# A change to a kernel

A Trainium2 kernel in raw Bass. Each change is traced through the code before it is run; then its result is given, and at the end why.

## The inputs

From the reference program:

~~~python
kernel_name = 'mk_conv_preact_d1_conv_nchw64_8447ec'
_drawn_inputs = setup_inputs
def setup_inputs(seed: int = 0):
    np.random.seed(seed)
    _w = jnp.asarray
    def _rec_inputs():
        import jax
        import jax.numpy as jnp
        _gk = jax.random.key(seed)
        x = -0.0009438 + 1 * jax.random.normal(jax.random.fold_in(_gk, 1), (2, 64, 96, 96), jnp.float32)
        return x
    x = _rec_inputs()
    def _L0_conv_setup():
        import jax, jax.numpy as jnp
        import numpy as np
        C = 64
        def conv1x1(x, w, b):
            return jnp.einsum('bchw,oc->bohw', x, w) + b[None, :, None, None]
        key = jax.random.key(seed)
        ks = jax.random.split(key, 7)
        B, H, W = (2, 96, 96)
        s = 1.0 / np.sqrt(C)
        return {'frame': jax.random.normal(ks[0], (B, C, H, W), dtype=jnp.float32), 'theta_w': jax.random.uniform(ks[1], (C, C), jnp.float32, -s, s), 'theta_b': jax.random.uniform(ks[2], (C,), jnp.float32, -s, s), 'phi_w': jax.random.uniform(ks[3], (C, C), jnp.float32, -s, s), 'phi_b': jax.random.uniform(ks[4], (C,), jnp.float32, -s, s), 'W_w': jax.random.uniform(ks[5], (C, C), jnp.float32, -s, s), 'W_b': jax.random.uniform(ks[6], (C,), jnp.float32, -s, s)}
    _L0_conv_all = _L0_conv_setup()
    _L0_conv_in = {k: v for k, v in _L0_conv_all.items() if k in ('theta_w', 'theta_b', 'phi_w', 'phi_b', 'W_w', 'W_b', )}
    del _L0_conv_all
    return {
        "x": x,
        "L0_conv_theta_w": _L0_conv_in["theta_w"],
        "L0_conv_theta_b": _L0_conv_in["theta_b"],
        "L0_conv_phi_w": _L0_conv_in["phi_w"],
        "L0_conv_phi_b": _L0_conv_in["phi_b"],
        "L0_conv_W_w": _L0_conv_in["W_w"],
        "L0_conv_W_b": _L0_conv_in["W_b"],
    }
def setup_inputs(seed=0):
    import zlib
    import numpy as np
    out = dict(_drawn_inputs(seed))
    spreads = {}
    factors = {}
    for name, (base, spread) in spreads.items():
        noise = np.random.default_rng([zlib.crc32(name.encode()), seed]).standard_normal(out[name].shape)
        drawn = base * np.exp(spread * noise) if base else spread * noise
        out[name] = jnp.asarray(drawn.astype(out[name].dtype))
    for name, factor in factors.items():
        out[name] = (out[name] * factor).astype(out[name].dtype)
    return out
~~~

## The kernel

This version passes the check below.

~~~python
from contextlib import ExitStack
import concourse.bass as bass
from concourse import mybir
F32 = mybir.dt.float32
I32 = mybir.dt.int32
ACT = mybir.ActivationFunctionType
ALU = mybir.AluOpType
AX = mybir.AxisListType
NORM_GROUPS = 32
NORM_EPS = 1e-5
P = 128
HALF = 512
CHUNK = 2 * HALF
G = 3
RING = 3
SLOTS = 12
LOAD = 3
LOW_LAG = 10
UP_LAG = LOW_LAG + 1
ADD_LAG = UP_LAG + 1
PREPARE = 5
RSQRT_GUESS = 0x5F3759DF
NEWTON_STEPS = 3
def attention_kernel(nc, x, wide_weights, narrow_weights, out):
    B, C, N = x.shape
    NCH = N // CHUNK
    UNITS = NCH * G
    GROUPS = N // (P * G)
    TG = B * GROUPS
    GM = G * P
    SWAP = GROUPS - 1
    LAST = TG * NCH - 1
    TAIL = TG * NCH - LOW_LAG
    assert C * 2 == P and N % CHUNK == 0 and N % GM == 0 and B == 2
    assert UNITS % RING == 0
    with ExitStack() as ctx:
        def sb(name, shape, dt=F32):
            return ctx.enter_context(nc.sbuf_tensor(name, shape, dt))
        def sem(name):
            return ctx.enter_context(nc.semaphore(name))
        probs = sb("probs", [P, SLOTS, G, CHUNK])
        g = sb("g", [P, NCH, HALF])
        acc = sb("acc", [P, NCH, HALF])
        v_scaled = sb("v_scaled", [P, 2, NCH, G, C])
        y = sb("y", [P, 2, G, P])
        v = sb("v", [P, 2, G, C])
        x_group = sb("x_group", [P, 2, GM])
        stage = sb("stage", [P, HALF])
        wide_sb = sb("wide_sb", [P, P + 1])
        norm_mean_sb, W_b = wide_sb[:, 0:P], wide_sb[:, P:P + 1]
        narrow_sb = v_scaled[0:C, 1, :, :, :].rearrange("p j b c -> p (j b c)")[:, 0:3 * P + C + 1]
        phi2_sb, theta2_sb, theta_b_wide = (narrow_sb[:, i * P:(i + 1) * P] for i in range(3))
        W_T_sb, phi_b = narrow_sb[:, 3 * P:3 * P + C], narrow_sb[:, 3 * P + C:3 * P + C + 1]
        made_weights = sb("made_weights", [P, 3 * C + 1])
        A_T, WX_T, v_bias = (made_weights[:, i * C:(i + 1) * C] for i in range(3))
        y_b = made_weights[:, 3 * C:3 * C + 1]
        neg_max = sb("neg_max", [P, 2, UNITS])
        chunk_sum = sb("chunk_sum", [P, 2, UNITS])
        neg_max_all = sb("neg_max_all", [P, G])
        max_diff = sb("max_diff", [P, UNITS])
        correction = sb("correction", [P, UNITS])
        corrected_sum = sb("corrected_sum", [P, UNITS])
        total = sb("total", [P, G])
        inv_total = sb("inv_total", [P, G])
        factor = sb("factor", [P, NCH, G])
        bn = sb("bn", [P, NCH, 6])
        half_stat = sb("half_stat", [P, B, 2])
        mean = sb("mean", [P, B])
        rstd = sb("rstd", [P, B])
        spread = sb("spread", [P, 1])
        second = sb("second", [P, B])
        variance = sb("variance", [P, 1])
        shifted = sb("shifted", [P, 1], I32)
        guess = sb("guess", [P, 1], I32)
        y0 = sb("y0", [P, 1])
        newton = sb("newton", [P, 1])
        root_step = sb("root_step", [P, 1])
        table_load = sb("table_load", [P, 1])
        ring = ctx.enter_context(nc.psum_tensor("ring", [P, RING, CHUNK], F32))
        zbank = ctx.enter_context(nc.psum_tensor("zbank", [P, 2, HALF], F32))
        weights_loaded = sem("weights_loaded")
        x0_loaded = [sem(f"x0_loaded{k}") for k in range(NCH // LOAD)]
        x_group_loaded = [sem(f"x_group_loaded{k}") for k in range(2)]
        stage_loaded = sem("stage_loaded")
        acc_loaded = [sem(f"acc_loaded{j}") for j in range(NCH)]
        out_stored = [sem(f"out_stored{j}") for j in range(NCH)]
        table_ready = sem("table_ready")
        weights_full = sem("weights_full")
        weights_made = sem("weights_made")
        bn_taken = sem("bn_taken")
        half_stat_made = sem("half_stat_made")
        second_made = sem("second_made")
        mean_full = sem("mean_full")
        mean_made = sem("mean_made")
        variance_full = sem("variance_full")
        variance_read = sem("variance_read")
        rstd_made = sem("rstd_made")
        stat_step = sem("stat_step")
        g0_ready = sem("g0_ready")
        g_ready = sem("g_ready")
        group0_ready = sem("group0_ready")
        group_ready = sem("group_ready")
        y_full = sem("y_full")
        v_full = sem("v_full")
        yv_read = sem("yv_read")
        scores_made = sem("scores_made")
        max_taken = sem("max_taken")
        probs_made = sem("probs_made")
        dve_step = sem("dve_step")
        diff_made = sem("diff_made")
        correction_made = sem("correction_made")
        factor_made = sem("factor_made")
        v_made = sem("v_made")
        z_done = sem("z_done")
        added = sem("added")
        x_halves = x.rearrange("b c (j h n) -> b h c j n", h=2, n=HALF)
        out_halves = out.rearrange("b c (j h n) -> b h c j n", h=2, n=HALF)
        V_PIECES = ((0, 1), (1, 3), (3, NCH))
        v_piece_at = {j0: i for i, (j0, _) in enumerate(V_PIECES)}
        LINKS = 4
        def place(c):
            return c // NCH, c % NCH
        def z_place(c):
            if c < TAIL:
                return zbank[:, c % 2, :]
            at = (c - TAIL) % (2 * RING)
            return ring[:, at // 2, at % 2 * HALF:(at % 2 + 1) * HALF]
        def turns(turn):
            for t in range(TG + 1):
                turn(t)
        block = ctx.enter_context(nc.Block())
        @block.sync
        def _(sp):
            for k in range(NCH // LOAD):
                js = slice(k * LOAD, (k + 1) * LOAD)
                sp.dma_start(acc[0:C, js, :], x_halves[0, 0, :, js, :]).then_inc(x0_loaded[k], 16)
            def load_group(batch, t, parity):
                m0 = (t - batch * GROUPS) * GM
                for h in range(2):
                    sp.dma_start(x_group[h * C:(h + 1) * C, parity, :],
                                 x[batch, :, bass.ds(m0, GM)]).then_inc(x_group_loaded[parity], 16)
            load_group(0, 0, 0)
            load_group(0, 1, 1)
            def load_stage(n):
                for h in range(2):
                    sp.dma_start(stage[h * C:(h + 1) * C, :], x_halves[1, h, :, n % NCH, :]
                                 ).then_inc(stage_loaded, 16)
            def store(c):
                group, j = place(c)
                sp.wait_ge(added, c + 1)
                for h in range(2):
                    sp.dma_start(out_halves[group // GROUPS, h, :, j, :],
                                 acc[h * C:(h + 1) * C, j, :]).then_inc(out_stored[j], 16)
            def reload(c):
                j = c % NCH
                sp.wait_ge(out_stored[j], 32)
                for h in range(2):
                    sp.dma_start(acc[h * C:(h + 1) * C, j, :], x_halves[1, h, :, j, :]).then_inc(acc_loaded[j], 16)
            def turn(t):
                if t + 2 < TG:
                    sp.wait_ge(v_full, t + 1)
                    sp.wait_ge(y_full, t + 1)
                    load_group((t + 2) // GROUPS, t + 2, t % 2)
                if t == SWAP - 1:
                    for n in range(NCH + 1):
                        if n:
                            sp.wait_ge(bn_taken, NCH + n)
                        load_stage(n)
                if t == SWAP:
                    for n in range(NCH + 1, 2 * NCH):
                        sp.wait_ge(g_ready, n - 1)
                        load_stage(n)
                for j in range(NCH):
                    if GROUPS <= t < GROUPS + 2:
                        c = NCH * t + j - ADD_LAG
                        if c // NCH == SWAP:
                            store(c)
                        if c >= 1 and (c - 1) // NCH == SWAP:
                            reload(c - 1)
            turns(turn)
            for c in range(LAST - NCH + 1, LAST + 1):
                store(c)
            for j in range(NCH):
                sp.wait_ge(out_stored[j], 32 * B)
        @block.tensor
        def _(pe):
            def scores(t, k):
                j, b = k // G, k % G
                if UNITS * t + k >= RING:
                    pe.wait_ge(probs_made, UNITS * t + k - RING + 1)
                if b == 0:
                    if t % GROUPS == 0:
                        if t == 0 and j == 0:
                            pe.wait_ge(g0_ready, 1)
                        else:
                            pe.wait_ge(g_ready, (NCH if t else 0) + j)
                    if t == 0 and j == 0:
                        pe.wait_ge(yv_read, 2)
                    if j == PREPARE + 1 and t < TG - 1:
                        pe.wait_ge(yv_read, 2 * t + 4)
                    if t == SWAP and j == 1:
                        pe.wait_ge(mean_made, 2)
                    if t == SWAP and j == 2:
                        pe.wait_ge(variance_read, 2)
                for r in range(2):
                    rows = slice(r * C, (r + 1) * C)
                    for half in range(2):
                        last = nc.tensor.matmul(
                            ring[half * C:(half + 1) * C, b, r * HALF:(r + 1) * HALF],
                            y[rows, t % 2, b, half * C:(half + 1) * C], g[rows, j, :], start=True, stop=True)
                last.then_inc(scores_made, 1)
            def second_product(row, c, b, first, final):
                group, j = place(c)
                rows = slice(row * C, (row + 1) * C)
                for h in range(2):
                    last = nc.tensor.matmul(
                        z_place(c)[h * C:(h + 1) * C, :], v_scaled[rows, group % 2, j, b, :],
                        probs[rows, c % SLOTS, b, h * HALF:(h + 1) * HALF], start=first, stop=final)
                return last
            def second_products(t, j, between):
                low, up = NCH * t + j - LOW_LAG, NCH * t + j - UP_LAG
                has_low, has_up = 0 <= low <= LAST, up >= 0
                if has_low:
                    group, at = place(low)
                    if at in v_piece_at:
                        pe.wait_ge(v_made, len(V_PIECES) * group + v_piece_at[at] + 1)
                    if low >= 2 and t < TG:
                        pe.wait_ge(added, low - 1)
                    if t == TG:
                        n = low - TAIL
                        if n < 2 * RING:
                            pe.wait_ge(probs_made, UNITS * TG - RING + n // 2 + 1)
                        else:
                            pe.wait_ge(added, low - 2 * RING + 1)
                for b in range(G):
                    if has_low:
                        last = second_product(0, low, b, b == 0, False)
                    if has_up:
                        if b == 0:
                            pe.wait_ge(z_done, NCH * t + j - LOW_LAG)
                        last = second_product(1, up, b, False, b == G - 1)
                    if b == 0:
                        between()
                last.then_inc(z_done, 1)
            def make_yv(t):
                parity = t % 2
                if t:
                    pe.wait_ge(group_ready, t)
                else:
                    pe.wait_ge(group0_ready, 1)
                lower, upper = x_group[0:C, parity, :], x_group[C:P, parity, :]
                for b in range(G):
                    for half in range(2):
                        m0 = b * P + half * C
                        last_v = nc.tensor.matmul(ring[half * C:(half + 1) * C, 0, b * C:(b + 1) * C],
                                                  lower[:, m0:m0 + C], WX_T[0:C, :], start=True, stop=True)
                        if b == 0:
                            last_y = nc.tensor.matmul(ring[half * C:(half + 1) * C, 0, HALF:HALF + GM],
                                                      A_T[C:P, :], upper, start=True, stop=True)
                last_y.then_inc(y_full, 1)
                last_v.then_inc(v_full, 1)
            def mean_over_group(stat, slot):
                return nc.tensor.matmul(ring[:, slot, 0:1], norm_mean_sb, stat, start=True, stop=True)
            pe.wait_ge(weights_loaded, 32)
            nc.tensor.matmul(ring[:, 0, 0:C], phi2_sb, theta2_sb[:, 0:C], start=True, stop=True)
            nc.tensor.matmul(ring[:, 0, C:2 * C], theta2_sb, W_T_sb, start=True, stop=True)
            nc.tensor.matmul(ring[:, 0, 2 * C:3 * C], theta_b_wide, W_T_sb, start=True, stop=True)
            nc.tensor.matmul(ring[:, 0, 3 * C:3 * C + 1], theta2_sb, phi_b, start=True, stop=True
                             ).then_inc(weights_full, 1)
            pe.wait_ge(half_stat_made, 1)
            mean_over_group(half_stat[:, 0, 0:1], 1).then_inc(mean_full, 1)
            pe.wait_ge(second_made, 1)
            mean_over_group(second[:, 0:1], 2).then_inc(variance_full, 1)
            pe.wait_ge(weights_made, 1)
            make_yv(0)
            def turn(t):
                for j in range(NCH):
                    if t < TG:
                        for k in range(G * j, G * j + G):
                            scores(t, k)
                    def between():
                        if j == PREPARE and t < TG - 1 or t == SWAP and j < 2:
                            pe.wait_ge(probs_made, UNITS * t + G * j + 1)
                        if j == PREPARE and t < TG - 1:
                            make_yv(t + 1)
                        if t == SWAP and j == 0:
                            pe.wait_ge(half_stat_made, 2)
                            mean_over_group(half_stat[:, 1, 0:1], 0).then_inc(mean_full, 1)
                        if t == SWAP and j == 1:
                            pe.wait_ge(second_made, 2)
                            mean_over_group(second[:, 1:2], 0).then_inc(variance_full, 1)
                    if NCH * t + j >= LOW_LAG:
                        second_products(t, j, between)
                    else:
                        between()
            turns(turn)
            for j in range(NCH, NCH + UP_LAG - NCH):
                second_products(TG, j, lambda: None)
        @block.scalar
        def _(act):
            for k in range(NCH // LOAD):
                js = slice(k * LOAD, (k + 1) * LOAD)
                act.dma_start(acc[C:P, js, :], x_halves[0, 1, :, js, :]).then_inc(x0_loaded[k], 16)
            act.wait_ge(table_ready, 1)
            nc.scalar.activation(table_load[:, :], table_load[:, :], ACT.Exp)
            def turn(t):
                if t == TG:
                    return
                for j in range(NCH):
                    if NCH * t + j >= SLOTS:
                        act.wait_ge(z_done, NCH * t + j - SLOTS + UP_LAG - LOW_LAG + 1)
                    for b in range(G):
                        k = G * j + b
                        act.wait_ge(max_taken, UNITS * t + k + 1)
                        nc.scalar.activation(probs[:, (NCH * t + j) % SLOTS, b, :], ring[:, b, :], ACT.Exp,
                                             bias=neg_max[:, t % 2, k:k + 1],
                                             accum_out=chunk_sum[:, t % 2, k:k + 1]).then_inc(probs_made, 1)
                act.wait_ge(diff_made, t + 1)
                nc.scalar.activation(correction[:, :], max_diff[:, :], ACT.Exp).then_inc(correction_made, 1)
            turns(turn)
        @block.vector
        def _(dve):
            stat_steps = [0]
            def stat_link(ins):
                stat_steps[0] += 1
                ins.then_inc(stat_step, 1)
                dve.wait_ge(stat_step, stat_steps[0])
            def aggregate(batch):
                dve.wait_ge(bn_taken, NCH * (batch + 1))
                nc.vector.bn_aggr(half_stat[:, batch, :], bn[:, :, :].rearrange("p j s -> p (j s)")
                                  ).then_inc(half_stat_made, 1)
            def second_moment(batch, slot):
                dve.wait_ge(mean_full, batch + 1)
                nc.vector.tensor_copy(mean[:, batch:batch + 1], ring[:, slot, 0:1]).then_inc(mean_made, 1)
                dve.wait_ge(mean_made, batch + 1)
                stat_link(nc.vector.tensor_tensor(spread[:, :], half_stat[:, batch, 0:1], mean[:, batch:batch + 1],
                                                  ALU.subtract))
                nc.vector.scalar_tensor_tensor(second[:, batch:batch + 1], spread[:, :], spread[:, :],
                                               half_stat[:, batch, 1:2], ALU.mult, ALU.add).then_inc(second_made, 1)
            def inverse_root(batch, slot):
                dve.wait_ge(variance_full, batch + 1)
                nc.vector.tensor_scalar(variance[:, :], ring[:, slot, 0:1], NORM_EPS, None,
                                        ALU.add).then_inc(variance_read, 1)
                dve.wait_ge(variance_read, batch + 1)
                stat_link(nc.vector.tensor_scalar(shifted[:, :], variance[:, :].bitcast(I32), 1, None,
                                                  ALU.logical_shift_right))
                stat_link(nc.vector.tensor_scalar(guess[:, :], shifted[:, :], -1.0, float(RSQRT_GUESS),
                                                  ALU.mult, ALU.add))
                root = guess[:, :].bitcast(F32)
                for s in range(NEWTON_STEPS):
                    stat_link(nc.vector.scalar_tensor_tensor(y0[:, :], root, variance[:, :], root, ALU.mult, ALU.mult))
                    stat_link(nc.vector.tensor_scalar(newton[:, :], y0[:, :], -0.5, 1.5, ALU.mult, ALU.add))
                    if s < NEWTON_STEPS - 1:
                        stat_link(nc.vector.tensor_tensor(root_step[:, :], root, newton[:, :], ALU.mult))
                        root = root_step[:, :]
                nc.vector.tensor_tensor(rstd[:, batch:batch + 1], root, newton[:, :], ALU.mult).then_inc(rstd_made, 1)
            def take_yv(t):
                parity = (t + 1) % 2
                dve.wait_ge(y_full, t + 2)
                nc.vector.tensor_scalar(y[:, parity, :, :].rearrange("p b m -> p (b m)"), ring[:, 0, HALF:HALF + GM],
                                        y_b, None, ALU.add).then_inc(yv_read, 1)
                dve.wait_ge(v_full, t + 2)
                if t > 0:
                    dve.wait_ge(v_made, len(V_PIECES) * t)
                nc.vector.tensor_tensor(v[:, parity, :, :], ring[:, 0, 0:G * C].rearrange("p (b c) -> p b c", b=G),
                                        v_bias.unsqueeze(1).to_broadcast([P, G, C]), ALU.add).then_inc(yv_read, 1)
            def add_z(t, j):
                c = NCH * t + j - ADD_LAG
                group, at = place(c)
                dve.wait_ge(z_done, NCH * t + j - ADD_LAG + 2)
                if group >= GROUPS:
                    dve.wait_ge(acc_loaded[at], 32)
                if group % GROUPS == SWAP:
                    ins = nc.vector.scalar_tensor_tensor(acc[:, at, :], z_place(c), W_b, acc[:, at, :],
                                                         ALU.add, ALU.add)
                else:
                    ins = nc.vector.tensor_tensor(acc[:, at, :], z_place(c), acc[:, at, :], ALU.add)
                ins.then_inc(added, 1)
            def take_max(t, k):
                dve.wait_ge(scores_made, UNITS * t + k + 1)
                nc.vector.tensor_reduce(neg_max[:, t % 2, k:k + 1], ring[:, k % RING, :],
                                        AX.X, ALU.max, negate=True).then_inc(max_taken, 1)
            def join_maxima(t):
                dve.wait_ge(max_taken, UNITS * t + UNITS)
                chunk_max = neg_max[:, t % 2, :].rearrange("p (j b) -> p j b", b=G)
                nc.vector.tensor_reduce(neg_max_all[:, :], chunk_max.rearrange("p j b -> p b j"), AX.X, ALU.min
                                        ).then_inc(dve_step, 1)
                dve.wait_ge(dve_step, LINKS * t + 1)
                nc.vector.tensor_tensor(max_diff[:, :].rearrange("p (j b) -> p j b", b=G),
                                        neg_max_all[:, :].unsqueeze(1).to_broadcast([P, NCH, G]),
                                        chunk_max, ALU.subtract).then_inc(diff_made, 1)
            def join_sums(t, parity):
                dve.wait_ge(correction_made, t + 1)
                dve.wait_ge(probs_made, UNITS * t + UNITS)
                nc.vector.tensor_tensor(corrected_sum[:, :], chunk_sum[:, parity, :], correction[:, :], ALU.mult
                                        ).then_inc(dve_step, 1)
                dve.wait_ge(dve_step, LINKS * t + 2)
                nc.vector.tensor_reduce(total[:, :], corrected_sum[:, :].rearrange("p (j b) -> p b j", b=G),
                                        AX.X, ALU.add).then_inc(dve_step, 1)
                dve.wait_ge(dve_step, LINKS * t + 3)
                nc.vector.reciprocal(inv_total[:, :], total[:, :]).then_inc(dve_step, 1)
                dve.wait_ge(dve_step, LINKS * t + 4)
                nc.vector.tensor_tensor(factor[:, :, :], correction[:, :].rearrange("p (j b) -> p j b", b=G),
                                        inv_total[:, :].unsqueeze(1).to_broadcast([P, NCH, G]),
                                        ALU.mult).then_inc(factor_made, 1)
            def normalise(dst, src, batch):
                return nc.vector.tensor_scalar(dst, src, mean[:, batch:batch + 1], rstd[:, batch:batch + 1],
                                               ALU.subtract, ALU.mult)
            nc.vector.memset(table_load[:, :], 0.0).then_inc(table_ready, 1)
            for k in range(NCH // LOAD):
                if k == NCH // LOAD - 1:
                    dve.wait_ge(weights_full, 1)
                    nc.vector.tensor_copy(made_weights[:, :], ring[:, 0, 0:3 * C + 1]).then_inc(weights_made, 1)
                dve.wait_ge(x0_loaded[k], 32)
                for j in range(k * LOAD, (k + 1) * LOAD):
                    nc.vector.bn_stats(bn[:, j, :], acc[:, j, :]).then_inc(bn_taken, 1)
            aggregate(0)
            second_moment(0, 1)
            inverse_root(0, 2)
            dve.wait_ge(rstd_made, 1)
            dve.wait_ge(x_group_loaded[0], 32)
            normalise(x_group[:, 0, :], x_group[:, 0, :], 0).then_inc(group0_ready, 1)
            normalise(g[:, 0, :], acc[:, 0, :], 0).then_inc(g0_ready, 1)
            take_yv(-1)
            def turn(t):
                for j in range(NCH):
                    if NCH * t + j >= ADD_LAG:
                        add_z(t, j)
                    if t == TG:
                        if j == 0:
                            join_sums(TG - 1, (TG - 1) % 2)
                        continue
                    for k in range(G * j, G * j + G):
                        take_max(t, k)
                        if k == 0 and t:
                            join_sums(t - 1, (t - 1) % 2)
                    if j == NCH - 1:
                        join_maxima(t)
                    if j == PREPARE and t < TG - 1:
                        take_yv(t)
                    if t == SWAP - 1:
                        dve.wait_ge(stage_loaded, 32 * (j + 1))
                        nc.vector.bn_stats(bn[:, j, :], stage[:, :]).then_inc(bn_taken, 1)
                        if j == NCH - 1:
                            aggregate(1)
                    if t == SWAP and j == 0:
                        second_moment(1, 0)
                    if t == SWAP and j == 1:
                        inverse_root(1, 0)
            turns(turn)
            for j in range(NCH, NCH + ADD_LAG - NCH):
                add_z(TG, j)
        @block.gpsimd
        def _(pool):
            for dst, src in ((narrow_sb, narrow_weights), (wide_sb, wide_weights)):
                pool.dma_start(dst[:, :], src).then_inc(weights_loaded, 16)
            def normalise(dst, src, batch):
                return nc.gpsimd.tensor_scalar(dst, src, mean[:, batch:batch + 1], rstd[:, batch:batch + 1],
                                               ALU.subtract, ALU.mult)
            def normalise_group(t):
                parity = (t + 1) % 2
                pool.wait_ge(rstd_made, (t + 1) // GROUPS + 1)
                pool.wait_ge(x_group_loaded[parity], 32 * ((t + 1) // 2 + 1))
                group = x_group[:, parity, :]
                normalise(group, group, (t + 1) // GROUPS).then_inc(group_ready, 1)
            pool.wait_ge(rstd_made, 1)
            for j in range(1, NCH):
                normalise(g[:, j, :], acc[:, j, :], 0).then_inc(g_ready, 1)
            def turn(t):
                if t:
                    parity = (t - 1) % 2
                    pool.wait_ge(factor_made, t)
                    if t >= 2:
                        pool.wait_ge(z_done, NCH * t - 2 * NCH + 1)
                    for j0, j1 in V_PIECES:
                        nc.gpsimd.tensor_tensor(
                            v_scaled[:, parity, j0:j1, :, :],
                            v[:, parity, :, :].unsqueeze(1).to_broadcast([P, j1 - j0, G, C]),
                            factor[:, j0:j1, :].unsqueeze(3).to_broadcast([P, j1 - j0, G, C]),
                            ALU.mult).then_inc(v_made, 1)
                if t < TG - 1:
                    normalise_group(t)
                if t == SWAP:
                    for j in range(NCH):
                        n = NCH + j
                        pool.wait_ge(stage_loaded, 32 * (n + 1))
                        pool.wait_ge(scores_made, UNITS * SWAP + G * j + G)
                        normalise(g[:, j, :], stage[:, :], 1).then_inc(g_ready, 1)
            turns(turn)
def kernel(x, L0_conv_theta_w, L0_conv_theta_b, L0_conv_phi_w, L0_conv_phi_b, L0_conv_W_w, L0_conv_W_b):
    import numpy as np
    import concourse.bacc as bacc
    from concourse.bass_utils import run_bass_kernel_spmd as run
    x = np.asarray(x)
    B, C, H, W = x.shape
    channel = np.arange(2 * C) % C
    per_group = C // NORM_GROUPS
    same = channel[:, None] // per_group == channel[None, :] // per_group
    theta, phi, W_out, theta_b, phi_b, W_b = (np.asarray(a) for a in (
        L0_conv_theta_w, L0_conv_phi_w, L0_conv_W_w, L0_conv_theta_b, L0_conv_phi_b, L0_conv_W_b))
    norm_mean = np.where(same, np.float32(1 / (2 * per_group)), np.float32(0))
    arrays = {
        "x": np.ascontiguousarray(x.reshape(B, C, H * W)),
        "wide_weights": np.concatenate([norm_mean, np.tile(W_b, 2)[:, None]], axis=1),
        "narrow_weights": np.concatenate([np.tile(phi, (1, 2)), np.tile(theta, (1, 2)),
                                          np.tile(theta_b[:, None], (1, 2 * C)), W_out.T, phi_b[:, None]], axis=1),
    }
    nc = bacc.Bacc("TRN2", target_bir_lowering=False, num_devices=1)
    args = [nc.dram_tensor(name, a.shape, mybir.dt.from_np(a.dtype), kind="ExternalInput").ap()
            for name, a in arrays.items()]
    out = nc.dram_tensor("out", (B, C, H * W), F32, kind="ExternalOutput").ap()
    attention_kernel(nc, *args, out)
    result = run(nc, [arrays], core_ids=[0])
    return result.results[0]["out"].reshape(B, C, H, W)
~~~

## The check

Each version is built for the chip and then run in the instruction-level simulator with its race detector on. The run must end, and the outputs must be finite and agree with the reference within bounds. A version can fail by a data race, a semaphore race, a deadlock, NaN or inf, wrong values, a read of memory that it has not written, or a refusal by the build. The simulator fills memory that was never written with NaN and refuses most reads of bytes that still belong to an earlier tile.

## Change 1, to the kernel above

~~~diff
--- before.py
+++ after.py
@@ -17,6 +17,7 @@
 LOAD = 3
 LOW_LAG = 10
 UP_LAG = LOW_LAG + 1
+V_AT, V_STEP, Y_AT = 192, 192, 256
 ADD_LAG = UP_LAG + 1
 PREPARE = 5
 RSQRT_GUESS = 0x5F3759DF
@@ -28,6 +29,7 @@
     GROUPS = N // (P * G)
     TG = B * GROUPS
     GM = G * P
+    OWN = GM // 2
     SWAP = GROUPS - 1
     LAST = TG * NCH - 1
     TAIL = TG * NCH - LOW_LAG
@@ -42,7 +44,7 @@
         g = sb("g", [P, NCH, HALF])
         acc = sb("acc", [P, NCH, HALF])
         v_scaled = sb("v_scaled", [P, 2, NCH, G, C])
-        y = sb("y", [P, 2, G, P])
+        y = sb("y", [P, 2, GM])
         v = sb("v", [P, 2, G, C])
         x_group = sb("x_group", [P, 2, GM])
         stage = sb("stage", [P, HALF])
@@ -100,9 +102,10 @@
         g_ready = sem("g_ready")
         group0_ready = sem("group0_ready")
         group_ready = sem("group_ready")
-        y_full = sem("y_full")
-        v_full = sem("v_full")
+        row0_full = sem("row0_full")
+        row1_full = sem("row1_full")
         yv_read = sem("yv_read")
+        y_copied = [sem(f"y_copied{k}") for k in range(2)]
         scores_made = sem("scores_made")
         max_taken = sem("max_taken")
         probs_made = sem("probs_made")
@@ -141,6 +144,12 @@
                                  x[batch, :, bass.ds(m0, GM)]).then_inc(x_group_loaded[parity], 16)
             load_group(0, 0, 0)
             load_group(0, 1, 1)
+            def copy_y(t):
+                parity = t % 2
+                sp.wait_ge(yv_read, 2 * t + 1)
+                for h in range(2):
+                    own, other = slice(h * C, (h + 1) * C), slice((1 - h) * C, (2 - h) * C)
+                    sp.dma_start(y[other, parity, OWN:GM], y[own, parity, 0:OWN]).then_inc(y_copied[parity], 16)
             def load_stage(n):
                 for h in range(2):
                     sp.dma_start(stage[h * C:(h + 1) * C, :], x_halves[1, h, :, n % NCH, :]
@@ -157,15 +166,19 @@
                 for h in range(2):
                     sp.dma_start(acc[h * C:(h + 1) * C, j, :], x_halves[1, h, :, j, :]).then_inc(acc_loaded[j], 16)
             def turn(t):
+                if t < TG - 1 and t != SWAP - 1:
+                    copy_y(t + 1)
                 if t + 2 < TG:
-                    sp.wait_ge(v_full, t + 1)
-                    sp.wait_ge(y_full, t + 1)
+                    sp.wait_ge(row0_full, t + 1)
+                    sp.wait_ge(row1_full, t + 1)
                     load_group((t + 2) // GROUPS, t + 2, t % 2)
                 if t == SWAP - 1:
                     for n in range(NCH + 1):
                         if n:
                             sp.wait_ge(bn_taken, NCH + n)
                         load_stage(n)
+                        if n == PREPARE + 1:
+                            copy_y(t + 1)
                 if t == SWAP:
                     for n in range(NCH + 1, 2 * NCH):
                         sp.wait_ge(g_ready, n - 1)
@@ -196,6 +209,8 @@
                             pe.wait_ge(g_ready, (NCH if t else 0) + j)
                     if t == 0 and j == 0:
                         pe.wait_ge(yv_read, 2)
+                    if t and j == 0:
+                        pe.wait_ge(y_copied[t % 2], 32 * ((t + 1) // 2))
                     if j == PREPARE + 1 and t < TG - 1:
                         pe.wait_ge(yv_read, 2 * t + 4)
                     if t == SWAP and j == 1:
@@ -205,9 +220,10 @@
                 for r in range(2):
                     rows = slice(r * C, (r + 1) * C)
                     for half in range(2):
+                        m0 = (b * P + half * C + r * OWN) % GM
                         last = nc.tensor.matmul(
                             ring[half * C:(half + 1) * C, b, r * HALF:(r + 1) * HALF],
-                            y[rows, t % 2, b, half * C:(half + 1) * C], g[rows, j, :], start=True, stop=True)
+                            y[rows, t % 2, m0:m0 + C], g[rows, j, :], start=True, stop=True)
                 last.then_inc(scores_made, 1)
             def second_product(row, c, b, first, final):
                 group, j = place(c)
@@ -242,23 +258,44 @@
                     if b == 0:
                         between()
                 last.then_inc(z_done, 1)
-            def make_yv(t):
-                parity = t % 2
-                if t:
-                    pe.wait_ge(group_ready, t)
-                else:
-                    pe.wait_ge(group0_ready, 1)
-                lower, upper = x_group[0:C, parity, :], x_group[C:P, parity, :]
+            def make_first_yv():
+                pe.wait_ge(group0_ready, 1)
+                lower, upper = x_group[0:C, 0, :], x_group[C:P, 0, :]
                 for b in range(G):
                     for half in range(2):
                         m0 = b * P + half * C
                         last_v = nc.tensor.matmul(ring[half * C:(half + 1) * C, 0, b * C:(b + 1) * C],
                                                   lower[:, m0:m0 + C], WX_T[0:C, :], start=True, stop=True)
-                        if b == 0:
-                            last_y = nc.tensor.matmul(ring[half * C:(half + 1) * C, 0, HALF:HALF + GM],
-                                                      A_T[C:P, :], upper, start=True, stop=True)
-                last_y.then_inc(y_full, 1)
-                last_v.then_inc(v_full, 1)
+                for half in range(2):
+                    for part in range(2):
+                        m0 = (half + part) % 2 * OWN
+                        at = HALF + part * OWN
+                        last_y = nc.tensor.matmul(ring[half * C:(half + 1) * C, 0, at:at + OWN],
+                                                  A_T[C:P, :], upper[:, m0:m0 + OWN], start=True, stop=True)
+                last_v.then_inc(row0_full, 1)
+                last_y.then_inc(row1_full, 1)
+            def make_yv(t):
+                parity = t % 2
+                pe.wait_ge(group_ready, t)
+                for b in (0, 2, 1):
+                    r = b // 2
+                    rows = slice(r * C, (r + 1) * C)
+                    for half in range(2):
+                        m0 = b * P + half * C
+                        last = nc.tensor.matmul(
+                            ring[half * C:(half + 1) * C, 0, V_AT + b * V_STEP:V_AT + b * V_STEP + C],
+                            x_group[rows, parity, m0:m0 + C], WX_T[rows, :], start=True, stop=True)
+                last_of_row = [None, None]
+                for half in range(2):
+                    for r in range(2):
+                        rows = slice(r * C, (r + 1) * C)
+                        m0 = half * OWN + r * OWN // 2
+                        at = r * HALF + Y_AT
+                        last_of_row[r] = nc.tensor.matmul(
+                            ring[half * C:(half + 1) * C, 0, at:at + OWN // 2],
+                            A_T[rows, :], x_group[rows, parity, m0:m0 + OWN // 2], start=True, stop=True)
+                last_of_row[0].then_inc(row0_full, 1)
+                last_of_row[1].then_inc(row1_full, 1)
             def mean_over_group(stat, slot):
                 return nc.tensor.matmul(ring[:, slot, 0:1], norm_mean_sb, stat, start=True, stop=True)
             pe.wait_ge(weights_loaded, 32)
@@ -272,7 +309,7 @@
             pe.wait_ge(second_made, 1)
             mean_over_group(second[:, 0:1], 2).then_inc(variance_full, 1)
             pe.wait_ge(weights_made, 1)
-            make_yv(0)
+            make_first_yv()
             def turn(t):
                 for j in range(NCH):
                     if t < TG:
@@ -356,13 +393,20 @@
                 nc.vector.tensor_tensor(rstd[:, batch:batch + 1], root, newton[:, :], ALU.mult).then_inc(rstd_made, 1)
             def take_yv(t):
                 parity = (t + 1) % 2
-                dve.wait_ge(y_full, t + 2)
-                nc.vector.tensor_scalar(y[:, parity, :, :].rearrange("p b m -> p (b m)"), ring[:, 0, HALF:HALF + GM],
-                                        y_b, None, ALU.add).then_inc(yv_read, 1)
-                dve.wait_ge(v_full, t + 2)
+                dve.wait_ge(row0_full, t + 2)
+                dve.wait_ge(row1_full, t + 2)
+                if t < 0:
+                    y_made = ring[:, 0, HALF:HALF + GM]
+                    v_parts = ring[:, 0, 0:G * C].rearrange("p (b c) -> p b c", b=G)
+                    nc.vector.tensor_scalar(y[:, 0, :], y_made, y_b, None, ALU.add).then_inc(yv_read, 1)
+                else:
+                    y_made = ring[:, 0, :].rearrange("p (r n) -> p r n", r=2)[:, :, Y_AT:Y_AT + OWN // 2]
+                    v_parts = ring[:, 0, V_AT:V_AT + G * V_STEP].rearrange("p (b c) -> p b c", b=G)[:, :, 0:C]
+                    nc.vector.tensor_scalar(y[:, parity, 0:OWN].rearrange("p (r n) -> p r n", r=2), y_made,
+                                            y_b, None, ALU.add).then_inc(yv_read, 1)
                 if t > 0:
                     dve.wait_ge(v_made, len(V_PIECES) * t)
-                nc.vector.tensor_tensor(v[:, parity, :, :], ring[:, 0, 0:G * C].rearrange("p (b c) -> p b c", b=G),
+                nc.vector.tensor_tensor(v[:, parity, :, :], v_parts,
                                         v_bias.unsqueeze(1).to_broadcast([P, G, C]), ALU.add).then_inc(yv_read, 1)
             def add_z(t, j):
                 c = NCH * t + j - ADD_LAG
~~~

### Trace

1. Hunks in order.
 - Constants: `V_AT, V_STEP, Y_AT = 192, 192, 256`; `OWN = 192`. `y` becomes `[P, 2, GM]`, the same bytes.
 - Semaphores: `y_full`, `v_full` become `row0_full`, `row1_full`; two `y_copied` are new.
 - Sync: `copy_y` (two SBUF-to-SBUF DMAs), placed at the head of each turn before turn 47, except turn 22 where it sits inside the stage loop.
 - `scores`: a wait on `y_copied`, and a row-dependent `m0`.
 - Tensor: `make_first_yv` and a new `make_yv` over both row halves, into ring slot 0.
 - Vector: `take_yv` waits on both row semaphores and reads new PSUM columns.

 Numbers: NCH=9, UNITS=27, GROUPS=24, TG=48, GM=384, SWAP=23.

2. PSUM columns in `make_yv`. Slot 0 covers two banks, columns 0..511 and 512..1023. The v blocks sit at 192..255 (b=0), 384..447 (b=1) and 576..639 (b=2). `r = b // 2` gives rows 0, 0, 1. The y blocks are at 256..351 (r=0) and 768..863 (r=1). Nothing overlaps. Could two row tiles write one bank at once, which the Trainium skill's PSUM page calls a collision? Row 0 writes only columns below 512 and row 1 only columns above, so each row tile has its own bank. In `make_first_yv`, v from the lower rows goes to 0..191, and y from the upper rows goes to 512..895. These are separate too, and each output stays within one bank. Every matmul is a single start/stop, so no partial sum is lost to a cleared bit.

3. Operands. `A_T[rows, :]` and `WX_T[rows, :]` are now read on both halves. `made_weights` was written on all 128 partitions, from `phi2_sb` and `theta2_sb`, which are tiled twice, so both halves hold the same values. `x_group` is loaded for h=0 and h=1 from the same DRAM columns and normalised on all partitions. Stationary and moving operands share their start partition, 0 or 64. Legal and equal.

4. Meaning of `y`. For half h, part r: `m0 = half*OWN + r*96`, so PSUM partitions of half h hold m = 192h..192h+191, in two parts of 96. `take_yv` reads `"p (r n) -> p r n"` with r=2, columns 256..351 of each bank, into `y[:, parity, 0:OWN]` in order. `copy_y` then puts each half's 192 columns into the other half's columns 192..383. So row 0 holds m at index m, and row 1 holds m at index (m+192) mod 384.
 `scores` uses `(b*P + half*C + r*OWN) % GM`. For b=2, half=1, r=1 this is 320+192=512, mod 384 = 128, which holds m=320. All starts are multiples of 64 and 384 is 6 blocks, so no block wraps past the end.
 In the first group, part 0 has `m0 = half*192` and part 1 the other half, which is the same layout, copied whole by `y[:, 0, :]`. The v view, `192:768` as three steps of 192 with `[:, :, 0:C]`, hits the three v blocks.

5. Semaphore counts. `make_first_yv` brings each row semaphore to 1 and `make_yv(t)` to t+1. `take_yv(t)` waits for t+2, after `make_yv(t+1)`. Each signal is on the last matmul of its row, v included: row 0's y follows b=1, and row 1's y follows b=2. `load_group` waits for both at t+1, so reads of x_group slot `t % 2` are over.
 `yv_read` is 2 after the first take. `take_yv(t)` makes it 2t+3 after y and 2t+4 after v. `copy_y(t+1)` waits `2*(t+1)+1` = 2t+3, exactly the y write.
 `y_copied`: the wait is `32 * ((t + 1) // 2)`. t=1: slot 1, 32; t=2: slot 0, 32; t=3: slot 1, 64; t=23: slot 1, 384, for the twelve odd copies 1..23; t=47: 768, for 24 copies. All are exact.

6. Can a later copy fill an earlier `y_copied` wait? `copy_y(t+2)` is issued after `take_yv(t+1)`, which needs `make_yv(t+2)` in turn t+1, which is after tensor passed its wait for t. The chain orders them. The two DMAs of one copy are awaited together at their full 32, as the DMA page requires.

7. Memory ordering on `y`. Does `take_yv(t)` overwrite y that scores of turn t-1 or an older copy still reads? Vector waits on matmuls issued in turn t, after turn t-1's scores; the TensorE page says matmuls complete in program order. Tensor had also waited for `y_copied` of turn t-1, so that copy's reads are done. The copy's own writes into columns 192..383 wait on `yv_read`, and hence on the same chain. The two DMAs touch disjoint halves and columns. Slot 1's columns 192..383 are first written by `copy_y(1)`, before the wait in turn 1. Closed.

8. PSUM reuse. `make_yv(t+1)` still waits for `probs_made` of slot 0 at j=5, and scores at j=6 wait `yv_read` 2t+4. Vector reads both banks of slot 0 while tensor can write only zbank, which is in other banks.

9. Does `copy_y` at the head of a sync turn block later sync work into a cycle? Ordinary turn t: it waits for vector turn t, j=5. `load_group(t+2)` follows, and is needed by pool in turn t+1. No cycle.
 Turn 22: vector at j waits `stage_loaded` 32*(j+1). `copy_y(23)` comes after `load_stage(6)`, which waited `bn_taken` 15, that is j=5's bn_stats, after `take_yv(22)`. So the copy's wait is already met and j=6 has its stage.

10. Turn 23: `copy_y(24)` waits for `take_yv(23)`, and `load_stage(10..)` now comes behind it. `take_yv(23)` needs `group_ready` 24, from pool's `normalise_group(23)`, which precedes pool's stage loop. That needs `rstd_made` 2 (vector turn 23, j=1) and group 24's load (sync turn 22). It also needs `v_made` 69, from the head of pool turn 23. None needs stage 10. Pool then finishes its loop and tensor's turn 24 gets `g_ready` 9+j.

11. Turns 24 and 25 hold the stores and reloads. In turn 24 `copy_y(25)` waits for vector turn 24, j=5, where the adds reach c=209, still group 23: no reload needed. Sync then stores 207..212 and reloads places 0..4. In turn 25 `copy_y(26)` waits for vector turn 25, j=5. Before that point vector needs `acc_loaded` at c=216, 217, 218, places 0, 1, 2. These were reloaded in turn 24. Afterwards sync reloads 5..8, first needed at j=8. The margin is two places, so no deadlock. Sync's turn 24 ends on `added` 213, vector turn 24 j=8, which needs nothing from tensor turn 25.

12. Ends: `copy_y(47)` is issued in turn 46, none in turn 47, matching `take_yv`, `t < TG - 1`. No old name `y_full` or `v_full` remains. Two semaphores are added, below the 256 on the core, of which some are reserved.

13. Forecast: no fault found. The riskiest access is the DMA-copied half of `y` read by `scores`; `pe.wait_ge(y_copied[t % 2], 32 * ((t + 1) // 2))` closes it. The riskiest ordering is sync's turn 25, closed by the reloads of places 0..4 in turn 24. The version is expected to pass.

Verdict before the run: it passes the check (chance of passing: 90 in 100).

### Result

The version passed the check. It also gave the right result on a Trainium2 chip.

## Why change 1 passed

A near version deadlocked:

~~~text
DeadlockException: Deadlock detected!
simulate(): machine quiescent with 58 timeline(s) still parked — deadlock:
  core 0 I-15336: parked on SemWait { wait: SyncWait { sync_type: semaphore, id: 147, ant_name: Some("max_taken"), wait_mode: sem_ge_imm, wait_value: Some(598), wait_reg: None }, receive_overhead_ns: 8 }
  core 0 I-19038: parked on SemWait { wait: SyncWait { sync_type: semaphore, id: 106, ant_name: Some("stage_loaded"), wait_mode: sem_ge_imm, wait_value: Some(32), wait_reg: None }, receive_overhead_ns: 7 }
[cut]
~~~

From that version to this one:

~~~diff
--- before.py
+++ after.py
@@ -167,5 +167,5 @@
                     sp.dma_start(acc[h * C:(h + 1) * C, j, :], x_halves[1, h, :, j, :]).then_inc(acc_loaded[j], 16)
             def turn(t):
-                if t < TG - 1:
+                if t < TG - 1 and t != SWAP - 1:
                     copy_y(t + 1)
                 if t + 2 < TG:
@@ -178,4 +178,6 @@
                             sp.wait_ge(bn_taken, NCH + n)
                         load_stage(n)
+                        if n == PREPARE + 1:
+                            copy_y(t + 1)
                 if t == SWAP:
                     for n in range(NCH + 1, 2 * NCH):
~~~

The place most easily broken is sync turn 22 (`SWAP - 1`). `copy_y(23)` waits for `yv_read` 47, raised by `take_yv(22)` at j=5 of vector turn 22. In that turn vector ends every j, from j=0 on, with `dve.wait_ge(stage_loaded, 32 * (j + 1))`, and those loads come from the same sync turn.

The near version ran `copy_y` at the head of this turn as well, under `if t < TG - 1:`. Sync then waited for j=5 before issuing `load_stage(0)`, while vector waited at j=0 for that load. The message fits: `stage_loaded` at 32 is vector's j=0 wait, and `max_taken` at 598 = 27*22 + 3 + 1 is scalar's wait for the first unit of j=1. Sync's own parked wait is likely in the cut part.

The passing version excludes that turn and calls `copy_y(t + 1)` after `load_stage(6)`. That load follows `bn_taken` 15, j=5's `bn_stats`, which vector issues after `take_yv(22)`; stage 6 is already on its way for j=6. The rule comes from the code and the message: an in-order queue must not wait for a step that needs a load queued behind it.

The trace in hindsight. The forecast was right. Step 9 decided it: it took turn 22 apart from the ordinary turns and found the copy behind `load_stage(6)`, so its wait is met and j=6 has its stage. Steps 10 and 11 made the same test for turns 23 to 25. Recounted: `bn_taken` 15, `yv_read` 47 for group 23, `y_copied` 384 at t=23 and 768 at t=47, reloads of places 0..4 in turn 24 all agree. The run settles the doubts over turn order; the chip's right result is a separate finding. No step rested on left-out lines.

To carry over. When a waiting DMA is added to an in-order queue that also issues loads, check each special turn: the step it waits for must not need a load queued behind it.
